# A change to a kernel

A Trainium2 kernel in raw Bass. Each change is traced through the code before it is run; then its result is given, and at the end why.

## The inputs

From the reference program:

~~~python
kernel_name = 'mk_adaln_d1_jaxref_r8_e93e4c'
_drawn_inputs = setup_inputs
def setup_inputs(seed: int=0):
    np.random.seed(seed)
    _w = jnp.asarray
    def _L0_attn_setup():
        import jax, jax.numpy as jnp
        import numpy as np
        B, T, D = (4, 512, 128)
        EPS = 1e-06
        key = jax.random.key(seed)
        ks = jax.random.split(key, 9)
        s = 0.02
        f32 = jnp.float32
        return {'x_seq': jax.random.normal(ks[0], (B, T, D), f32), 'W_q': jax.random.normal(ks[1], (D, D), f32) * s, 'b_q': jax.random.normal(ks[2], (D,), f32) * s, 'W_k': jax.random.normal(ks[3], (D, D), f32) * s, 'b_k': jax.random.normal(ks[4], (D,), f32) * s, 'W_v': jax.random.normal(ks[5], (D, D), f32) * s, 'b_v': jax.random.normal(ks[6], (D,), f32) * s, 'W_a': jax.random.normal(ks[7], (D, D), f32) * s, 'b_a': jax.random.normal(ks[8], (D,), f32) * s}
    _L0_attn_in = _L0_attn_setup()
    def _L0_ffn_setup():
        import jax, jax.numpy as jnp
        import numpy as np
        B, S, D, H, E, K = (4, 128, 128, 256, 8, 2)
        key = jax.random.key(seed)
        ks = jax.random.split(key, 5)
        s = 0.02
        return {'x': jax.random.normal(ks[0], (B, S, D), jnp.float32), 'W1': jax.random.normal(ks[1], (E, H, D), jnp.float32) * s, 'b1': jnp.zeros((E, H), jnp.float32), 'W2': jax.random.normal(ks[2], (E, D, H), jnp.float32) * s, 'b2': jnp.zeros((E, D), jnp.float32), 'Wg': jax.random.normal(ks[3], (E, D), jnp.float32) * s, 'bg': jnp.zeros((E,), jnp.float32)}
    _L0_ffn_in = _L0_ffn_setup()
    _L0_c = _w((lambda *s: np.random.randn(*s).astype(np.float32) * 0.05)(16, 128))
    _L0_wmod = _w((lambda *s: np.random.randn(*s).astype(np.float32) * 0.05)(128, 6 * 128) * 128 ** (-0.5))
    _d = {'L0_attn_x_seq': _L0_attn_in['x_seq'], 'L0_attn_W_q': _L0_attn_in['W_q'], 'L0_attn_b_q': _L0_attn_in['b_q'], 'L0_attn_W_k': _L0_attn_in['W_k'], 'L0_attn_b_k': _L0_attn_in['b_k'], 'L0_attn_W_v': _L0_attn_in['W_v'], 'L0_attn_b_v': _L0_attn_in['b_v'], 'L0_attn_W_a': _L0_attn_in['W_a'], 'L0_attn_b_a': _L0_attn_in['b_a'], 'L0_ffn_W1': _L0_ffn_in['W1'], 'L0_ffn_b1': _L0_ffn_in['b1'], 'L0_ffn_W2': _L0_ffn_in['W2'], 'L0_ffn_b2': _L0_ffn_in['b2'], 'L0_ffn_Wg': _L0_ffn_in['Wg'], 'L0_ffn_bg': _L0_ffn_in['bg'], 'L0_c': _L0_c, 'L0_wmod': _L0_wmod}
    _x0 = _d['L0_attn_x_seq']
    _d['L0_attn_x_seq'] = jax.random.normal(jax.random.fold_in(jax.random.key(seed), 1), (16, 256, 128), dtype=_x0.dtype)
    del _x0
    return _d
def setup_inputs(seed=0):
    import zlib
    import numpy as np
    out = dict(_drawn_inputs(seed))
    spreads = {'L0_ffn_b1': (0.0, 0.8), 'L0_ffn_b2': (0.0, 0.456), 'L0_ffn_bg': (0.0, 0.717)}
    factors = {'L0_attn_W_q': 8.0,
     'L0_attn_b_q': 48.165,
     'L0_attn_W_k': 8.0,
     'L0_attn_b_k': 60.669,
     'L0_attn_W_v': 6.253,
     'L0_attn_b_v': 8.0,
     'L0_attn_W_a': 8.0,
     'L0_attn_b_a': 8.0,
     'L0_ffn_W1': 7.168,
     'L0_ffn_W2': 5.469,
     'L0_ffn_Wg': 3.318}
    for name, (base, spread) in spreads.items():
        noise = np.random.default_rng([zlib.crc32(name.encode()), seed]).standard_normal(out[name].shape)
        drawn = base * np.exp(spread * noise) if base else spread * noise
        out[name] = jnp.asarray(drawn.astype(out[name].dtype))
    for name, factor in factors.items():
        out[name] = (out[name] * factor).astype(out[name].dtype)
    return out
~~~

## The kernel

This version passes the check below. Parts that the changes do not touch are left out, as marked.

~~~python
from contextlib import ExitStack
import concourse.bass as bass
from concourse import mybir
F32 = mybir.dt.float32
F32R = mybir.dt.float32r
ALU = mybir.AluOpType
ACT = mybir.ActivationFunctionType
AX = mybir.AxisListType
P = 128
B, S, D = 16, 256, 128
E, H = 8, 256
HB = H // P
T = B * S
TG = 4 * P
G = T // TG
J = TG // P
BG = TG // S
JB = S // P
VW = D + 4
SEQUENCES = [slice(b * S, (b + 1) * S) for b in range(BG)]
WARM_START, WARM_SPLIT, WARM_DECAY, WARM_MASK, WARM_NORM, WARM_H2, WARM_H2_LOW = 13, 6, 8, 8, 40, 8, 3
COLUMNS = B + 3 + E * HB + E
SC = S + P
LN_EPS = 1e-5
DEN_EPS = 1e-6
LOG_EPS = 1e-6
A_LEAST = -69.0
G_LEAST = 0.25
def adaln_block(nc, x, w_att, columns, rows, w1t, w2t, b2, wmod, out, gate_rows):
    ctx = ExitStack()
    with ctx:
        def sb(name, shape, dt=F32):
            return ctx.enter_context(nc.sbuf_tensor(name, shape, dt))
        def sem(name):
            return ctx.enter_context(nc.semaphore(name))
        x_all = sb("x_all", [P, G * J, D])
        gates = sb("gates", [P, B, 2, D])
        mod = sb("mod", [P, 4, B])
        watt = sb("watt", [P, 4, D])
        watt_hi = sb("watt_hi", [P, 3, D], F32R)
        watt_lo = sb("watt_lo", [P, 3, D], F32R)
        w1 = sb("w1", [P, E * H])
        w1_hi = sb("w1_hi", [P, E * H], F32R)
        w1_lo = sb("w1_lo", [P, E * H], F32R)
        w2 = sb("w2", [P, E, HB, D])
        column_data = sb("column_data", [P, COLUMNS])
        row_data = sb("row_data", [P, D + E])
        c_in, bqka, b1, wg = (column_data[:, i:j] for i, j in ((0, B), (B, B + 3), (B + 3, B + 3 + E * HB),
                                                                (B + 3 + E * HB, COLUMNS)))
        bv, bgate = row_data[:, 0:D], row_data[:, D:D + E]
        b2d = sb("b2d", [P, J, D])
        b2_halves = sb("b2_halves", [P, J, D], F32R)
        ident = sb("ident", [P, P])
        causal = sb("causal", [P, SC])
        before = sb("before", [P, E, E])
        half_power = sb("half_power", [P, J])
        carrier = sb("carrier", [P, 1])
        log_bias = sb("log_bias", [P, 1])
        c_exp = sb("c_exp", [P, B])
        c_den = sb("c_den", [P, B])
# ... lines 61 to 113 left out
        comb_halves = sb("comb_halves", [P, 2, J, 2, E])
        combT = sb("combT", [P, P], F32R)
        relu = sb("relu", [P, 2, HB, TG])
        acc = sb("acc", [P, J, D])
        scaled = sb("scaled", [P, J, D])
        def bank(name):
            return ctx.enter_context(nc.psum_tensor(name, [P, 512], F32))
        z_ps = [bank("z0"), bank("z1")]
        y_ps = [bank("y0"), bank("y1")]
        bank_a, bank_b, bank_c, bank_d = bank("bank_a"), bank("bank_b"), bank("bank_c"), bank("bank_d")
        def halves_of(ps):
            return [ps[:, b * S:(b + 1) * S] for b in range(BG)]
        FIRST_XN1 = [bank_a[:, 0:S], bank_c[:, 0:S]]
        FIRST_A = [bank_b[:, 0:S], y_ps[1][:, 0:S]]
        FIRST_XN2 = [bank_b[:, 0:S], bank_c[:, 0:S]]
        def needed(g, b, apart):
            return BG * g + (b + 1 if apart else BG)
        in_columns, in_rows, in_wmod_a, in_wmod_b, in_x0, in_watt, in_b2, in_w1, in_w2, in_rest = (
            sem(n) for n in ("in_columns", "in_rows", "in_wmod_a", "in_wmod_b", "in_x0", "in_watt", "in_b2", "in_w1", "in_w2", "in_rest"))
        ident_made, pool_step, pool_const, b2_zero, v_ones = (sem(n) for n in ("ident_made", "pool_step", "pool_const", "b2_zero", "v_ones"))
        c_exp_done, silu_done, mod_mm, gate_mm, mod_ready, g_taken, gate_step, g_ready, g_stored, g_loaded = (
            sem(n) for n in ("c_exp_done", "silu_done", "mod_mm", "gate_mm", "mod_ready", "g_taken", "gate_step", "g_ready",
                             "g_stored", "g_loaded"))
        g0_loaded = sem("g0_loaded")
        watt_split, w1_high, w1_split, once_step = sem("watt_split"), sem("w1_high"), sem("w1_split"), sem("once_step")
        var1, rstd1, xn1, xn1_T, h1_act, h1_split = (
            sem(n) for n in ("var1", "rstd1", "xn1", "xn1_T", "h1_act", "h1_split"))
        a_mm, k_mm, q_mm, v_mm = sem("a_mm"), sem("k_mm"), sem("q_mm"), sem("v_mm")
        a_clamped, a_exp_done, a_logs, log_g_done, decay_done = (
            sem(n) for n in ("a_clamped", "a_exp_done", "a_logs", "log_g_done", "decay_done"))
        k_done, q_done, v_done, wk_done = sem("k_done"), sem("q_done"), sem("v_done"), sem("wk_done")
        s_mm, s_masked, av_mm = sem("s_mm"), sem("s_masked"), sem("av_mm")
        var2, rstd2, xn2, xn2_T, h2_act, h2_split = (
            sem(n) for n in ("var2", "rstd2", "xn2", "xn2_T", "h2_act", "h2_split"))
        logits_mm, gap_done, gap_exp, comb_done, comb_T, combT_done, b2_mm = (
            sem(n) for n in ("logits_mm", "gap_done", "gap_exp", "comb_done", "comb_T", "combT_done", "b2_mm"))
        z_mm, relu_done, y_mm, acc_step, acc_free, result, stored = (
            sem(n) for n in ("z_mm", "relu_done", "y_mm", "acc_step", "acc_free", "result", "stored"))
        mod_taken, mod_late, v_gated, x2_kept, norm_step = (sem(n) for n in ("mod_taken", "mod_late", "v_gated", "x2_kept", "norm_step"))
        in_x1, halved, b2_split, last_rows, last_step = (
            sem(n) for n in ("in_x1", "halved", "b2_split", "last_rows", "last_step"))
        att_step, route_step, rank_done, comb1_done = (
            sem(n) for n in ("att_step", "route_step", "rank_done", "comb1_done"))
        B2_AFTER = 5
        ACC_STEPS = E * J + 1
        def acc_steps(e):
            return (e + 1) * J + (e > B2_AFTER)
        x_dram = x.rearrange("(n p) d -> p n d", p=P)
        out_dram = out.rearrange("(n p) d -> p n d", p=P)
        def split_w1_low(engine, i):
            cols = slice(i * E * H // 4, (i + 1) * E * H // 4)
            engine.tensor_tensor(w1_lo[:, cols], w1[:, cols], w1_hi[:, cols].bitcast(F32),
                                 ALU.subtract).then_inc(w1_split, 1)
        block = ctx.enter_context(nc.Block())
        @block.sync
        def _(sp):
            sp.dma_start(x_all[:, 0:J, :], x_dram[:, 0:J, :]).then_inc(in_x0, 16)
            sp.dma_start(watt[:].rearrange("p m n -> p (m n)"), w_att).then_inc(in_watt, 16)
            sp.dma_start(x_all[:, J:2 * J, :], x_dram[:, J:2 * J, :]).then_inc(in_x1, 16)
            sp.dma_start(w1[:], w1t).then_inc(in_w1, 16)
            sp.dma_start(w2[:].rearrange("p e h n -> p (e h n)"), w2t).then_inc(in_w2, 16)
            sp.wait_ge(b2_zero, 1)
            for j in range(J):
                for row in (2 * E * j, P // 2 + 2 * E * j):
                    sp.dma_start(b2d[row:row + 2 * E, j, :], b2).then_inc(in_b2, 16)
            sp.wait_ge(g_ready, 1)
            sp.dma_start(gate_rows, g_out[:]).then_inc(g_stored, 16)
            sp.wait_ge(g_stored, 16)
            for some, loaded in ((slice(0, BG), g0_loaded), (slice(BG, B), g_loaded)):
                sp.dma_start(gates[:, some].rearrange("p b m n -> p (b m n)"),
                             gate_rows[some, :].rearrange("b n -> (b n)").partition_broadcast(P)).then_inc(loaded, 16)
                if some.start == 0:
                    sp.dma_start(x_all[:, 2 * J:G * J, :], x_dram[:, 2 * J:G * J, :]).then_inc(in_rest, 16)
            with sp.Fori(0, G - 1) as g:
                sp.wait_ge(result, g + 1)
                sp.dma_start(out_dram[:, bass.ts(g, J), :], x_all[:, bass.ts(g, J), :]).then_inc(stored, 16)
            for b in range(BG):
                rows = slice((G - 1) * J + b * JB, (G - 1) * J + (b + 1) * JB)
                sp.wait_ge(last_rows, b + 1)
                sp.dma_start(out_dram[:, rows, :], x_all[:, rows, :]).then_inc(stored, 16)
            sp.wait_ge(stored, 16 * (G - 1 + BG))
        @block.gpsimd
        def _(pool):
            nc.gpsimd.memset(ident[:], 1.0).then_inc(pool_step, 1)
            pool.wait_ge(pool_step, 1)
            nc.gpsimd.affine_select(out=ident[:], in_=ident[:], compare_op=ALU.is_equal, fill=0.0, base=0,
                                    pattern=[[1, P]], channel_multiplier=-1).then_inc(ident_made, 1)
            nc.gpsimd.memset(causal[:], 1.0).then_inc(pool_step, 1)
            nc.gpsimd.memset(before[:], 1.0).then_inc(pool_step, 1)
            nc.gpsimd.memset(half_power[:], -0.5).then_inc(pool_const, 1)
            nc.gpsimd.memset(log_bias[:], 1.0 + LOG_EPS).then_inc(pool_const, 1)
            nc.gpsimd.memset(v[:], 1.0).then_inc(v_ones, 1)
            nc.gpsimd.memset(scaled[:], 0.0).then_inc(acc_free, 1)
            nc.gpsimd.memset(b2d[:], 0.0).then_inc(b2_zero, 1)
            pool.wait_ge(pool_step, 3)
            for first in (0, S):
                nc.gpsimd.affine_select(out=causal[:, first:first + P], in_=causal[:, first:first + P],
                                        compare_op=ALU.is_ge, fill=0.0, base=0,
                                        pattern=[[1, P]], channel_multiplier=-1).then_inc(pool_const, 1)
            nc.gpsimd.affine_select(out=before[:], in_=before[:], compare_op=ALU.is_gt, fill=0.0, base=0,
                                    pattern=[[1, E], [-1, E]], channel_multiplier=0).then_inc(pool_const, 1)
            def rstd_of(g, var, var_ready, parts, power, rstd_done):
                for i in range(parts):
                    tiles = slice(i * J // parts, (i + 1) * J // parts)
                    pool.wait_ge(var_ready, parts * g + i + 1)
                    nc.gpsimd.tensor_tensor(power[:, tiles], var[:, tiles], half_power[:, tiles],
                                            ALU.pow).then_inc(rstd_done, 1)
            def gate_of(g, which):
                return gates[:, bass.ts(g, BG), which, :].unsqueeze(2).to_broadcast([P, BG, JB, D])
            def gate_v(g):
                for b in range(BG):
                    pool.wait_ge(v_done, BG * g + b + 1)
                    rows = v[:, b * JB:(b + 1) * JB, 0:D]
                    nc.gpsimd.tensor_tensor(rows, rows, gates[:, g * BG + b, 0, :].unsqueeze(1).to_broadcast([P, JB, D]),
                                            ALU.mult).then_inc(v_gated, 1)
            def finish(g):
                pool.wait_ge(x2_kept, g + 1)
                pool.wait_ge(acc_step, ACC_STEPS * (g + 1))
                nc.gpsimd.tensor_tensor(scaled[:].rearrange("p (b j) d -> p b j d", b=BG),
                                        acc[:].rearrange("p (b j) d -> p b j d", b=BG), gate_of(g, 1),
                                        ALU.mult).then_inc(acc_free, 1)
                pool.wait_ge(acc_free, g + 2)
                nc.gpsimd.tensor_tensor(x_all[:, bass.ts(g, J), :], scaled[:], x_all[:, bass.ts(g, J), :],
                                        ALU.add).then_inc(result, 1)
                pool.wait_ge(result, g + 1)
            def experts(g, following, preparing):
                if following:
                    gate_v(g + 1)
                if preparing:
                    rstd_of(g + 2, var_in, var1, 1, rstd_in, rstd1)
                if following:
                    rstd_of(g + 1, var_eps, var2, BG, rstd, rstd2)
                if following:
                    finish(g)
            pool.wait_ge(pool_const, 5)
            rstd_of(0, var_in, var1, 1, rstd_in, rstd1)
            pool.wait_ge(g0_loaded, 16)
            gate_v(0)
            rstd_of(1, var_in, var1, 1, rstd_in, rstd1)
            pool.wait_ge(w1_high, 1)
            split_w1_low(nc.gpsimd, 1)
            split_w1_low(nc.gpsimd, 2)
            rstd_of(0, var_eps, var2, BG, rstd, rstd2)
            split_w1_low(nc.gpsimd, 3)
            pool.wait_ge(g_loaded, 16)
            with pool.Fori(0, G - 2) as g:
                experts(g, True, True)
            experts(G - 2, True, False)
        @block.scalar
        def _(act):
            act.dma_start(column_data[:], columns).then_inc(in_columns, 16)
            act.dma_start(wm[:, 0:2, :].rearrange("p m n -> p (m n)"), wmod[:, 0:2 * D]).then_inc(in_wmod_a, 16)
            act.dma_start(wm[:, 2:6, :].rearrange("p m n -> p (m n)"), wmod[:, 2 * D:6 * D]).then_inc(in_wmod_b, 16)
            nc.scalar.preload_act_table_set("natural_log_exp_and_others")
            act.dma_start(row_data[:], rows.partition_broadcast(P)).then_inc(in_rows, 16)
            act.wait_ge(in_columns, 16)
            nc.scalar.activation(c_exp[:], c_in, ACT.Exp, scale=-1.0).then_inc(c_exp_done, 1)
            def modulate(g, dst, ready, places, apart, shift, done):
                for b in range(BG):
                    act.wait_ge(ready, needed(g, b, apart))
                    nc.scalar.activation(dst[:, b * S:(b + 1) * S], places[b], ACT.Identity,
                                         scale=mod_now[:, shift + 1, b:b + 1],
                                         bias=mod_now[:, shift, b:b + 1]).then_inc(done, 1)
            def h1_of(g, places, apart=False):
                act.wait_ge(mod_taken, g + 1)
                modulate(g, h1, xn1_T, places, apart, 0, h1_act)
            def a_of(g):
                for b, cols in enumerate(SEQUENCES):
                    act.wait_ge(a_clamped, BG * g + b + 1)
                    nc.scalar.activation(a_exp[:, cols], a_in[:, cols], ACT.Exp, scale=-1.0).then_inc(a_exp_done, 1)
                for b, cols in enumerate(SEQUENCES):
                    act.wait_ge(a_exp_done, BG * g + b + 1)
                    nc.scalar.activation(a_up[:, cols], a_exp[:, cols], ACT.Ln, scale=LOG_EPS,
                                         bias=log_bias[:]).then_inc(a_logs, 1)
                    nc.scalar.activation(a_down[:, cols], a_exp[:, cols], ACT.Ln, scale=1.0, bias=1.0).then_inc(a_logs, 1)
            def k_of(g):
                act.wait_ge(k_mm, g + 1)
                nc.scalar.activation(kT[:], bank_c[:], ACT.Relu, bias=bqka[:, 1:2]).then_inc(k_done, 1)
            def q_of(g):
                act.wait_ge(q_mm, g + 1)
                nc.scalar.activation(qT[:], bank_d[:], ACT.Relu, bias=bqka[:, 0:1]).then_inc(q_done, 1)
            def decay_of(g):
                for b, cols in enumerate(SEQUENCES):
                    act.wait_ge(log_g_done, BG * g + b + 1)
                    nc.scalar.activation(decay[:, cols], log_g[:, cols], ACT.Exp).then_inc(decay_done, 1)
            def h2_of(g, places, apart=False):
                modulate(g, h2, xn2_T, places, apart, 2, h2_act)
                nc.scalar.copy(x_all[:, bass.ts(g, J), :], x2[:]).then_inc(x2_kept, 1)
            def gap_of(g):
                act.wait_ge(gap_done, g + 1)
                nc.scalar.activation(p_gap[:], gap[:], ACT.Exp).then_inc(gap_exp, 1)
            def relu_of(g, e):
                for hb in range(HB):
                    act.wait_ge(z_mm, HB * (E * g + e) + hb + 1)
                    nc.scalar.activation(relu[:, e % 2, hb, :], z_ps[hb][:], ACT.Relu,
                                         bias=b1[:, HB * e + hb:HB * e + hb + 1]).then_inc(relu_done, 1)
            def experts(g, following):
                for e in range(E):
                    relu_of(g, e)
                    if e == 0:
                        gap_of(g)
                        if following:
                            h1_of(g + 1, halves_of(bank_a))
                    if following and e == 2:
                        a_of(g + 1)
                        k_of(g + 1)
                    if following and e == 3:
                        q_of(g + 1)
                        decay_of(g + 1)
                    if following and e == E - 1:
                        h2_of(g + 1, halves_of(bank_b))
# ... lines 325 to 331 left out
            act.wait_ge(in_w1, 16)
            nc.scalar.copy(w1_hi[:], w1[:]).then_inc(w1_high, 1)
            act.wait_ge(mod_late, 1)
            h2_of(0, FIRST_XN2, True)
# ... lines 336 to 338 left out
        ATT_STEPS = 3 * J + 3 * BG
        NORM_STEPS = 2 * J
        ROUTE_STEPS = J + 9
        @block.vector
        def _(dve):
            once = [0]
            def after_once(instruction):
                once[0] += 1
                instruction.then_inc(once_step, 1)
                dve.wait_ge(once_step, once[0])
            att_count, route_count = [0], [0]
            def att_signal(instruction):
                att_count[0] += 1
                instruction.then_inc(att_step, 1)
            def att_wait(g):
                dve.wait_ge(att_step, ATT_STEPS * g + att_count[0])
            def att_hold(g):
                att_wait(g)
                nc.vector.memset(carrier[:], 0.0)
            def route_signal(instruction):
                route_count[0] += 1
                instruction.then_inc(route_step, 1)
            def route_wait(g):
                dve.wait_ge(route_step, ROUTE_STEPS * g + route_count[0])
            def normalise(g, rows, at, mean_var, power, rstd_ready, parts, dst, done):
                for j in range(J):
                    if j % (J // parts) == 0:
                        dve.wait_ge(rstd_ready, parts * g + j * parts // J + 1)
                    nc.vector.tensor_scalar(dst[:, j, :], rows[:, at + j, :], mean_var[:, j, 0:1], power[:, j:j + 1],
                                            ALU.subtract, ALU.mult).then_inc(done, 1)
            def measure_in(g):
                for j in range(J):
                    nc.vector.bn_stats(stats_in[:, j, :], x_all[:, g * J + j, :]).then_inc(norm_step, 1)
                dve.wait_ge(norm_step, NORM_STEPS * g + J)
                nc.vector.memset(carrier[:], 0.0)
                for j in range(J):
                    nc.vector.bn_aggr(mv_in[:, j, :], stats_in[:, j, :]).then_inc(norm_step, 1)
                dve.wait_ge(norm_step, NORM_STEPS * (g + 1))
                nc.vector.tensor_scalar_add(var_in[:], mv_in[:, :, 1], LN_EPS).then_inc(var1, 1)
            def normalise_in(g):
                normalise(g, x_all, g * J, mv_in, rstd_in, rstd1, 1, xn_in, xn1)
            def take_mod(g):
                nc.vector.tensor_copy(mod_now[:], mod[:, :, bass.ts(g, BG)]).then_inc(mod_taken, 1)
            def split_h1(g):
                att_count[0] = 0
                for b, cols in enumerate(SEQUENCES):
                    dve.wait_ge(h1_act, BG * g + b + 1)
                    att_signal(nc.vector.tensor_copy(h1_hi[:, cols], h1[:, cols]))
                    att_wait(g)
                    nc.vector.tensor_tensor(h1_lo[:, cols], h1[:, cols], h1_hi[:, cols].bitcast(F32),
                                            ALU.subtract).then_inc(h1_split, 1)
            def clamp_a(g, places, apart=False):
                for b, cols in enumerate(SEQUENCES):
                    dve.wait_ge(a_mm, needed(g, b, apart))
                    nc.vector.tensor_scalar(a_in[:, cols], places[b], bqka[:, 2:3], A_LEAST, ALU.add,
                                            ALU.max).then_inc(a_clamped, 1)
            def v_of(g):
                dve.wait_ge(v_mm, g + 1)
                for b in range(BG):
                    rows = slice(b * JB, (b + 1) * JB)
                    nc.vector.tensor_tensor(v[:, rows, 0:D], bank_a[:].rearrange("p (j d) -> p j d", j=J)[:, rows, :],
                                            bv.unsqueeze(1).to_broadcast([P, JB, D]), ALU.add).then_inc(v_done, 1)
            def sum_logs(g):
                for b in range(BG):
                    dve.wait_ge(a_logs, 2 * (BG * g + b + 1))
                    back = slice(b * S + S - 1, b * S - 1 if b else None, -1)
                    nc.vector.tensor_tensor_scan(log_g[:, back], a_up[:, back], a_down[:, back], 0.0,
                                                 ALU.add, ALU.subtract).then_inc(log_g_done, 1)
            def decay_k(g):
                dve.wait_ge(k_done, g + 1)
                for b, cols in enumerate(SEQUENCES):
                    dve.wait_ge(decay_done, BG * g + b + 1)
                    nc.vector.tensor_tensor(wkT[:, cols], kT[:, cols], decay[:, cols], ALU.mult).then_inc(wk_done, 1)
            def mask_scores(g):
                for b, ps in enumerate((bank_b, bank_c)):
                    dve.wait_ge(s_mm, BG * g + b + 1)
                    nc.vector.tensor_tensor(scores[:, b, :], ps[:, 0:SC], causal[:], ALU.mult).then_inc(s_masked, 1)
            def add_attention(g):
                if not isinstance(g, int) or g > 0:
                    dve.wait_ge(x2_kept, g)
                x2_step = []
                for b, ps in enumerate((bank_d, bank_a)):
                    tiles = slice(b * JB, (b + 1) * JB)
                    dve.wait_ge(av_mm, BG * g + b + 1)
                    att_signal(nc.vector.tensor_scalar_add(
                        den[:, tiles], ps[:].rearrange("p (j n) -> p j n", j=JB)[:, :, D], DEN_EPS))
                    att_wait(g)
                    att_signal(nc.vector.reciprocal(rden[:, tiles], den[:, tiles]))
                    att_wait(g)
                    for j in range(JB):
                        t = b * JB + j
                        att_signal(nc.vector.scalar_tensor_tensor(
                            out=x2[:, t, :], in0=ps[:, j * S:j * S + D], scalar=rden[:, t:t + 1],
                            in1=x_all[:, g * J + t, :], op0=ALU.mult, op1=ALU.add))
                        x2_step.append(att_count[0])
                for b in range(BG):
                    tiles = slice(b * JB, (b + 1) * JB)
                    for j in range(b * JB, (b + 1) * JB):
                        dve.wait_ge(att_step, ATT_STEPS * g + x2_step[j])
                        att_signal(nc.vector.bn_stats(stats[:, j, :], x2[:, j, :]))
                    att_hold(g)
                    for j in range(b * JB, (b + 1) * JB):
                        att_signal(nc.vector.bn_aggr(mv[:, j, :], stats[:, j, :]))
                    att_wait(g)
                    nc.vector.tensor_scalar_add(var_eps[:, tiles], mv[:, tiles, 1], LN_EPS).then_inc(var2, 1)
                assert att_count[0] == ATT_STEPS, att_count
            def normalise_x2(g):
                normalise(g, x2, 0, mv, rstd, rstd2, BG, xn, xn2)
            def split_h2(g):
                for b, cols in enumerate(SEQUENCES):
                    dve.wait_ge(h2_act, BG * g + b + 1)
                    nc.vector.tensor_copy(h2_hi[:, cols], h2[:, cols]).then_inc(h2_split, 1)
                    dve.wait_ge(h2_split, 2 * (BG * g + b) + 1)
                    nc.vector.tensor_tensor(h2_lo[:, cols], h2[:, cols], h2_hi[:, cols].bitcast(F32),
                                            ALU.subtract).then_inc(h2_split, 1)
            def route(g):
                route_count[0] = 0
# ... lines 456 to 464 left out
                route_wait(g)
                nc.vector.tensor_tensor(gap[:], top[:, :, 1], top[:, :, 0], ALU.subtract).then_inc(gap_done, 1)
                route_signal(nc.vector.tensor_tensor(
                    equal[:], equal[:], before[:].unsqueeze(1).to_broadcast([P, J, E, E]), ALU.mult))
# ... lines 469 to 491 left out
            def split_comb(g):
                nc.vector.tensor_copy(comb_hi[:], comb[:]).then_inc(halved, 1)
                dve.wait_ge(halved, 3 * g + 1)
                hi, whole = (c.unsqueeze(1).to_broadcast([P, 2, J, E]) for c in (comb_hi[:].bitcast(F32), comb[:]))
                nc.vector.tensor_copy(comb_halves[:, :, :, 0, :], hi).then_inc(halved, 1)
                nc.vector.tensor_tensor(comb_halves[:, :, :, 1, :], whole, hi, ALU.subtract).then_inc(halved, 1)
            def copy_combT(g):
                dve.wait_ge(comb_T, g + 1)
                nc.vector.tensor_copy(combT[:], bank_c[:, 0:P]).then_inc(combT_done, 1)
# ... lines 501 to 518 left out
            def add_b2(g):
                dve.wait_ge(b2_mm, g + 1)
                dve.wait_ge(acc_step, ACC_STEPS * g + acc_steps(B2_AFTER))
                nc.vector.tensor_tensor(acc[:].rearrange("p j d -> p (j d)"), bank_c[:],
                                        acc[:].rearrange("p j d -> p (j d)"), ALU.add).then_inc(acc_step, 1)
            def experts(g, following, preparing):
                if following:
                    take_mod(g + 1)
                route(g)
                if following:
                    split_h1(g + 1)
                add_expert(g, 0)
                if following:
                    clamp_a(g + 1, halves_of(bank_b))
                add_expert(g, 1)
                if following:
                    v_of(g + 1)
                if preparing:
                    measure_in(g + 2)
                if following:
                    sum_logs(g + 1)
                if preparing:
                    normalise_in(g + 2)
                if following:
                    decay_k(g + 1)
                add_expert(g, 2)
                dve.wait_ge(comb_done, g + 1)
                split_comb(g)
                if following:
                    mask_scores(g + 1)
                add_expert(g, 3)
                if following:
                    add_attention(g + 1)
                add_expert(g, 4)
                if following:
                    normalise_x2(g + 1)
                copy_combT(g)
                add_expert(g, 5)
                add_b2(g)
                if following:
                    split_h2(g + 1)
                add_expert(g, 6)
                add_expert(g, 7)
            def finish_last():
# ... lines 563 to 566 left out
                for b in range(BG):
                    rows = slice(b * JB, (b + 1) * JB)
                    both = slice(g * J + b * JB, g * J + (b + 1) * JB)
                    dve.wait_ge(acc_step, ACC_STEPS * g + acc_steps(E - 1) - J + (b + 1) * JB)
                    nc.vector.tensor_tensor(scaled[:, rows, :], acc[:, rows, :],
                                            gates[:, g * BG + b, 1, :].unsqueeze(1).to_broadcast([P, JB, D]),
                                            ALU.mult).then_inc(last_step, 1)
                    dve.wait_ge(last_step, b + 1)
                    nc.vector.tensor_tensor(x_all[:, both, :], scaled[:, rows, :], x_all[:, both, :],
                                            ALU.add).then_inc(last_rows, 1)
            def take_modulation(i):
                dve.wait_ge(mod_mm, i + 1)
                mod_ps = z_ps[0][:, 2 * i * B:2 * (i + 1) * B].rearrange("p (m b) -> p m b", m=2)
                nc.vector.tensor_copy(mod[:, 2 * i, :], mod_ps[:, 0, :]).then_inc(mod_ready, 1)
                nc.vector.tensor_scalar_add(mod[:, 2 * i + 1, :], mod_ps[:, 1, :], 1.0).then_inc(mod_ready, 1)
                dve.wait_ge(mod_ready, 2 * (i + 1))
            dve.wait_ge(in_x0, 16)
            measure_in(0)
            dve.wait_ge(c_exp_done, 1)
            after_once(nc.vector.tensor_scalar_add(c_den[:], c_exp[:], 1.0))
            after_once(nc.vector.reciprocal(c_rec[:], c_den[:]))
            nc.vector.tensor_tensor(c_silu[:], c_in, c_rec[:], ALU.mult).then_inc(silu_done, 1)
            normalise_in(0)
            take_modulation(0)
            nc.vector.tensor_copy(mod_now[:, 0:2, :], mod[:, 0:2, 0:BG]).then_inc(mod_taken, 1)
            dve.wait_ge(in_watt, 16)
            after_once(nc.vector.tensor_copy(watt_hi[:], watt[:, 0:3, :]))
            nc.vector.tensor_tensor(watt_lo[:], watt[:, 0:3, :], watt_hi[:].bitcast(F32),
                                    ALU.subtract).then_inc(watt_split, 1)
            split_h1(0)
            dve.wait_ge(g_taken, 2)
            nc.vector.tensor_scalar(g_sign[:], g_raw[:], 0.0, 2.0, ALU.is_ge, ALU.mult).then_inc(gate_step, 1)
            nc.vector.tensor_scalar_max(g_mag[:], g_abs[:], G_LEAST).then_inc(gate_step, 1)
            dve.wait_ge(gate_step, 2)
            nc.vector.scalar_tensor_tensor(out=g_out[:], in0=g_sign[:], scalar=-1.0, in1=g_mag[:],
                                           op0=ALU.add, op1=ALU.mult).then_inc(g_ready, 1)
            clamp_a(0, FIRST_A, True)
            take_modulation(1)
            nc.vector.tensor_copy(mod_now[:, 2:4, :], mod[:, 2:4, 0:BG]).then_inc(mod_late, 1)
            dve.wait_ge(k_mm, 1)
            nc.vector.tensor_scalar(kT[:], bank_c[:], bqka[:, 1:2], 0.0, ALU.add, ALU.max).then_inc(k_done, 1)
            dve.wait_ge(q_mm, 1)
            nc.vector.tensor_scalar(qT[:], bank_d[:], bqka[:, 0:1], 0.0, ALU.add, ALU.max).then_inc(q_done, 1)
            sum_logs(0)
            decay_k(0)
            dve.wait_ge(in_rows, 16)
            dve.wait_ge(v_ones, 1)
            v_of(0)
            dve.wait_ge(pool_const, 5)
            mask_scores(0)
            dve.wait_ge(in_x1, 16)
            measure_in(1)
            add_attention(0)
            normalise_x2(0)
            dve.wait_ge(w1_high, 1)
            split_w1_low(nc.vector, 0)
            normalise_in(1)
            split_h2(0)
            dve.wait_ge(in_b2, 16 * 2 * J)
            after_once(nc.vector.tensor_copy(b2_halves[:], b2d[:]))
            nc.vector.tensor_tensor(b2_halves[P // 2:], b2d[P // 2:], b2_halves[P // 2:].bitcast(F32),
                                    ALU.subtract).then_inc(b2_split, 1)
            dve.wait_ge(in_rest, 16)
            with dve.Fori(0, G - 2) as g:
                experts(g, True, True)
            experts(G - 2, True, False)
            experts(G - 1, False, False)
            finish_last()
        @block.tensor
        def _(pe):
            def mm(dst, lhsT, rhs, start=True, stop=True):
                return nc.tensor.matmul(dst, lhsT, rhs, start=start, stop=stop)
            def in_halves(dst, w_hi, w_lo, m_hi, m_lo):
                mm(dst, w_hi, m_hi, stop=False)
                mm(dst, w_hi, m_lo, start=False, stop=False)
                return mm(dst, w_lo, m_hi, start=False)
            def transpose_rows(g, rows, ready, places, done):
                for b in range(BG):
                    pe.wait_ge(ready, J * g + (b + 1) * JB)
                    for j in range(JB):
                        last = nc.tensor.transpose(places[b][:, j * P:(j + 1) * P], rows[:, b * JB + j, :], ident[:])
                    last.then_inc(done, 1)
            def a_and_k(g, places):
                for b in range(BG):
                    cols = slice(b * S, (b + 1) * S)
                    pe.wait_ge(h1_split, BG * g + b + 1)
                    in_halves(places[b], watt_hi[:, 2, :], watt_lo[:, 2, :], h1_hi[:, cols], h1_lo[:, cols]).then_inc(a_mm, 1)
                in_halves(bank_c[:], watt_hi[:, 1, :], watt_lo[:, 1, :], h1_hi[:], h1_lo[:]).then_inc(k_mm, 1)
            def v_of(g):
                for j in range(J):
                    last = mm(bank_a[:, j * D:(j + 1) * D], h1[:, j * P:(j + 1) * P], watt[:, 3, :])
                last.then_inc(v_mm, 1)
            def q_of(g):
                in_halves(bank_d[:], watt_hi[:, 0, :], watt_lo[:, 0, :], h1_hi[:], h1_lo[:]).then_inc(q_mm, 1)
            def scores_of(g):
                pe.wait_ge(q_done, g + 1)
                for b, ps in enumerate((bank_b, bank_c)):
                    t0 = b * S
                    pe.wait_ge(wk_done, BG * g + b + 1)
                    mm(ps[:, 0:S], wkT[:, t0:t0 + P], qT[:, t0:t0 + S])
                    mm(ps[:, S:SC], wkT[:, t0 + P:t0 + S], qT[:, t0 + P:t0 + S]).then_inc(s_mm, 1)
            def values_of(g):
                for b, ps in enumerate((bank_d, bank_a)):
                    pe.wait_ge(v_gated, BG * g + b + 1)
                    pe.wait_ge(s_masked, BG * g + b + 1)
                    mm(ps[:, 0:D + 1], scores[:, b, 0:P], v[:, b * JB, 0:D + 1])
                    mm(ps[:, S:S + D + 1], scores[:, b, P:S], v[:, b * JB, 0:D + 1], stop=False)
                    mm(ps[:, S:S + D + 1], scores[:, b, S:SC], v[:, b * JB + 1, 0:D + 1],
                       start=False).then_inc(av_mm, 1)
            def logits_of(g):
                pe.wait_ge(h2_act, BG * (g + 1))
                if not isinstance(g, int) or g > 0:
                    pe.wait_ge(acc_step, ACC_STEPS * (g - 1) + acc_steps(B2_AFTER) + 1)
                for j in range(J):
                    last = mm(bank_c[:, j * E:(j + 1) * E], h2[:, j * P:(j + 1) * P], wg)
                last.then_inc(logits_mm, 1)
            def transpose_comb(g):
                pe.wait_ge(halved, 3 * (g + 1))
                nc.tensor.transpose(bank_c[:, 0:P], comb_halves[:].rearrange("p r j h e -> p (r j h e)"),
                                    ident[:]).then_inc(comb_T, 1)
            def b2_of(g):
                pe.wait_ge(combT_done, g + 1)
                pe.wait_ge(b2_split, 1)
                mm(bank_c[:], combT[:], b2_halves[:].rearrange("k j d -> k (j d)")).then_inc(b2_mm, 1)
            def hidden(g, e):
                for hb in range(HB):
                    if e > 0:
                        pe.wait_ge(relu_done, HB * (E * g + e - 1) + hb + 1)
                    w = slice((HB * e + hb) * P, (HB * e + hb + 1) * P)
                    in_halves(z_ps[hb][:], w1_hi[:, w], w1_lo[:, w], h2_hi[:], h2_lo[:]).then_inc(z_mm, 1)
            def expert_out(g, e):
                pe.wait_ge(relu_done, HB * (E * g + e) + HB)
                if e >= 2:
                    pe.wait_ge(acc_step, ACC_STEPS * g + acc_steps(e - 2))
                else:
                    pe.wait_ge(gap_done, g + 1)
                for j in range(J):
                    for hb in range(HB):
                        last = mm(y_ps[e % 2][:, j * D:(j + 1) * D], relu[:, e % 2, hb, j * P:(j + 1) * P],
                                  w2[:, e, hb, :], start=hb == 0, stop=hb == HB - 1)
                last.then_inc(y_mm, 1)
            def experts(g, following):
                hidden(g, 0)
                if following:
                    transpose_rows(g + 1, xn_in, xn1, halves_of(bank_a), xn1_T)
                hidden(g, 1)
                expert_out(g, 0)
                hidden(g, 2)
                if following:
                    a_and_k(g + 1, halves_of(bank_b))
                expert_out(g, 1)
                hidden(g, 3)
                if following:
                    v_of(g + 1)
                    q_of(g + 1)
                expert_out(g, 2)
                hidden(g, 4)
                expert_out(g, 3)
                if following:
                    scores_of(g + 1)
                hidden(g, 5)
                if following:
                    values_of(g + 1)
                expert_out(g, 4)
                hidden(g, 6)
                transpose_comb(g)
                expert_out(g, 5)
                hidden(g, 7)
                b2_of(g)
                if following:
                    transpose_rows(g + 1, xn, xn2, halves_of(bank_b), xn2_T)
                expert_out(g, 6)
                expert_out(g, 7)
                if following:
                    logits_of(g + 1)
                    pe.wait_ge(h2_split, 2 * BG * (g + 2))
            def keep_warm(count):
                for _ in range(count):
                    nc.tensor.transpose(z_ps[1][:, 0:P], ident[:], ident[:])
            pe.wait_ge(ident_made, 1)
            keep_warm(WARM_START)
            def modulation(places, chunks):
                for place, chunk in zip(places, chunks):
                    last = mm(z_ps[0][:, place * B:(place + 1) * B], wm[:, chunk, :], c_silu[:])
                last.then_inc(mod_mm, 1)
            pe.wait_ge(in_wmod_a, 16)
            pe.wait_ge(silu_done, 1)
            modulation((0, 1), (0, 1))
            transpose_rows(0, xn_in, xn1, FIRST_XN1, xn1_T)
            pe.wait_ge(in_wmod_b, 16)
            pe.wait_ge(mod_ready, 2)
            modulation((2, 3), (3, 4))
            for i, chunk in enumerate((2, 5)):
                last = mm(y_ps[0][0:B, i * D:(i + 1) * D], c_silu[:], wm[:, chunk, :])
            last.then_inc(gate_mm, 1)
            keep_warm(WARM_SPLIT)
            pe.wait_ge(watt_split, 1)
            a_and_k(0, FIRST_A)
            q_of(0)
            v_of(0)
            keep_warm(WARM_DECAY)
            scores_of(0)
            keep_warm(WARM_MASK)
            values_of(0)
            keep_warm(WARM_NORM)
            transpose_rows(0, xn, xn2, FIRST_XN2, xn2_T)
            keep_warm(WARM_H2)
            pe.wait_ge(in_columns, 16)
            logits_of(0)
            keep_warm(WARM_H2_LOW)
            pe.wait_ge(h2_split, 2 * BG)
            pe.wait_ge(w1_split, 4)
            pe.wait_ge(in_w2, 16)
            with pe.Fori(0, G - 1) as g:
                experts(g, True)
            experts(G - 1, False)
def kernel(**inputs):
    import numpy as np
    import concourse.bacc as bacc
    from concourse.bass_utils import run_bass_kernel_spmd
    def a(name):
        return np.asarray(inputs["L0_" + name])
    arrays = {
        "x": a("attn_x_seq").reshape(T, D),
        "w_att": np.concatenate([a(f"attn_W_{m}").T for m in "qkav"], axis=1),
        "columns": np.concatenate([a("c").T, np.stack([a(f"attn_b_{m}") for m in "qka"], axis=1),
                                   a("ffn_b1").reshape(E * HB, P).T, a("ffn_Wg").T], axis=1),
        "rows": np.concatenate([a("attn_b_v"), a("ffn_bg")]),
        "w1t": a("ffn_W1").transpose(2, 0, 1).reshape(D, E * H),
        "w2t": a("ffn_W2").reshape(E, D, HB, P).transpose(3, 0, 2, 1).reshape(P, E * HB * D),
        "b2": np.concatenate([a("ffn_b2")] * 2),
        "wmod": a("wmod"),
    }
    arrays = {name: np.ascontiguousarray(value) for name, value in arrays.items()}
    nc = bacc.Bacc("TRN2", target_bir_lowering=False, num_devices=1)
    args = {name: nc.dram_tensor(f"{name}_dram", value.shape, F32, kind="ExternalInput").ap()
            for name, value in arrays.items()}
    out = nc.dram_tensor("out_dram", (T, D), F32, kind="ExternalOutput").ap()
    gate_rows = nc.dram_tensor("gate_rows", (B, 2 * D), F32, kind="Internal").ap()
    adaln_block(nc, out=out, gate_rows=gate_rows, **args)
    got = run_bass_kernel_spmd(nc, [{f"{name}_dram": value for name, value in arrays.items()}], core_ids=[0])
    return got.results[0]["out_dram"].reshape(B, S, D)
~~~

## The check

Each version is built for the chip and then run in the instruction-level simulator with its race detector on. The run must end, and the outputs must be finite and agree with the reference within bounds. A version can fail by a data race, a semaphore race, a deadlock, NaN or inf, wrong values, a read of memory that it has not written, or a refusal by the build. The simulator fills memory that was never written with NaN and refuses most reads of bytes that still belong to an earlier tile.

## Change 1, to the kernel above

~~~diff
--- before.py
+++ after.py
@@ -18,7 +18,7 @@
 JB = S // P
 VW = D + 4
 SEQUENCES = [slice(b * S, (b + 1) * S) for b in range(BG)]
-WARM_START, WARM_SPLIT, WARM_DECAY, WARM_MASK, WARM_NORM, WARM_H2, WARM_H2_LOW = 13, 6, 8, 8, 40, 8, 3
+WARM_START, WARM_SPLIT, WARM_DECAY, WARM_MASK, WARM_NORM, WARM_H2, WARM_H2_LOW = 15, 0, 8, 8, 36, 8, 0
 COLUMNS = B + 3 + E * HB + E
 SC = S + P
 LN_EPS = 1e-5
@@ -150,8 +150,8 @@
         z_mm, relu_done, y_mm, acc_step, acc_free, result, stored = (
             sem(n) for n in ("z_mm", "relu_done", "y_mm", "acc_step", "acc_free", "result", "stored"))
         mod_taken, mod_late, v_gated, x2_kept, norm_step = (sem(n) for n in ("mod_taken", "mod_late", "v_gated", "x2_kept", "norm_step"))
-        in_x1, halved, b2_split, last_rows, last_step = (
-            sem(n) for n in ("in_x1", "halved", "b2_split", "last_rows", "last_step"))
+        in_x1, halved, b2_high, b2_split, last_rows, last_step = (
+            sem(n) for n in ("in_x1", "halved", "b2_high", "b2_split", "last_rows", "last_step"))
         att_step, route_step, rank_done, comb1_done = (
             sem(n) for n in ("att_step", "route_step", "rank_done", "comb1_done"))
         B2_AFTER = 5
@@ -160,10 +160,6 @@
             return (e + 1) * J + (e > B2_AFTER)
         x_dram = x.rearrange("(n p) d -> p n d", p=P)
         out_dram = out.rearrange("(n p) d -> p n d", p=P)
-        def split_w1_low(engine, i):
-            cols = slice(i * E * H // 4, (i + 1) * E * H // 4)
-            engine.tensor_tensor(w1_lo[:, cols], w1[:, cols], w1_hi[:, cols].bitcast(F32),
-                                 ALU.subtract).then_inc(w1_split, 1)
         block = ctx.enter_context(nc.Block())
         @block.sync
         def _(sp):
@@ -245,16 +241,27 @@
                     rstd_of(g + 1, var_eps, var2, BG, rstd, rstd2)
                 if following:
                     finish(g)
+            def low_of_w1(i):
+                cols = slice(i * E * H // 4, (i + 1) * E * H // 4)
+                nc.gpsimd.tensor_tensor(w1_lo[:, cols], w1[:, cols], w1_hi[:, cols].bitcast(F32),
+                                        ALU.subtract).then_inc(w1_split, 1)
             pool.wait_ge(pool_const, 5)
             rstd_of(0, var_in, var1, 1, rstd_in, rstd1)
             pool.wait_ge(g0_loaded, 16)
             gate_v(0)
+            pool.wait_ge(w1_high, 1)
+            low_of_w1(0)
             rstd_of(1, var_in, var1, 1, rstd_in, rstd1)
-            pool.wait_ge(w1_high, 1)
-            split_w1_low(nc.gpsimd, 1)
-            split_w1_low(nc.gpsimd, 2)
+            low_of_w1(1)
             rstd_of(0, var_eps, var2, BG, rstd, rstd2)
-            split_w1_low(nc.gpsimd, 3)
+            low_of_w1(2)
+            low_of_w1(3)
+            pool.wait_ge(in_b2, 16 * 2 * J)
+            nc.gpsimd.tensor_copy(b2_halves[:], b2d[:]).then_inc(b2_high, 1)
+            pool.wait_ge(b2_high, 1)
+            nc.gpsimd.tensor_tensor(b2_halves[P // 2:], b2d[P // 2:], b2_halves[P // 2:].bitcast(F32),
+                                    ALU.subtract).then_inc(b2_split, 1)
+            pool.wait_ge(b2_split, 1)
             pool.wait_ge(g_loaded, 16)
             with pool.Fori(0, G - 2) as g:
                 experts(g, True, True)
@@ -263,8 +270,8 @@
         def _(act):
             act.dma_start(column_data[:], columns).then_inc(in_columns, 16)
             act.dma_start(wm[:, 0:2, :].rearrange("p m n -> p (m n)"), wmod[:, 0:2 * D]).then_inc(in_wmod_a, 16)
+            nc.scalar.preload_act_table_set("natural_log_exp_and_others")
             act.dma_start(wm[:, 2:6, :].rearrange("p m n -> p (m n)"), wmod[:, 2 * D:6 * D]).then_inc(in_wmod_b, 16)
-            nc.scalar.preload_act_table_set("natural_log_exp_and_others")
             act.dma_start(row_data[:], rows.partition_broadcast(P)).then_inc(in_rows, 16)
             act.wait_ge(in_columns, 16)
             nc.scalar.activation(c_exp[:], c_in, ACT.Exp, scale=-1.0).then_inc(c_exp_done, 1)
@@ -618,14 +625,8 @@
             measure_in(1)
             add_attention(0)
             normalise_x2(0)
-            dve.wait_ge(w1_high, 1)
-            split_w1_low(nc.vector, 0)
+            split_h2(0)
             normalise_in(1)
-            split_h2(0)
-            dve.wait_ge(in_b2, 16 * 2 * J)
-            after_once(nc.vector.tensor_copy(b2_halves[:], b2d[:]))
-            nc.vector.tensor_tensor(b2_halves[P // 2:], b2d[P // 2:], b2_halves[P // 2:].bitcast(F32),
-                                    ALU.subtract).then_inc(b2_split, 1)
             dve.wait_ge(in_rest, 16)
             with dve.Fori(0, G - 2) as g:
                 experts(g, True, True)
@@ -689,6 +690,8 @@
                 pe.wait_ge(b2_split, 1)
                 mm(bank_c[:], combT[:], b2_halves[:].rearrange("k j d -> k (j d)")).then_inc(b2_mm, 1)
             def hidden(g, e):
+                if e % 2 == 0:
+                    pe.wait_ge(w1_split, e // 2 + 1)
                 for hb in range(HB):
                     if e > 0:
                         pe.wait_ge(relu_done, HB * (E * g + e - 1) + hb + 1)
@@ -775,7 +778,6 @@
             logits_of(0)
             keep_warm(WARM_H2_LOW)
             pe.wait_ge(h2_split, 2 * BG)
-            pe.wait_ge(w1_split, 4)
             pe.wait_ge(in_w2, 16)
             with pe.Fori(0, G - 1) as g:
                 experts(g, True)
~~~

### Trace

1. Hunks in order.
 - Warm-up counts: `WARM_SPLIT` 6→0, `WARM_H2_LOW` 3→0, `WARM_NORM` 40→36, `WARM_START` 13→15. They touch z_ps[1][:, 0:P] only.
 - New semaphore `b2_high`.
 - `split_w1_low` is removed, replaced by `low_of_w1` on gpsimd: w1, w1_hi, w1_lo, `w1_split`.
 - Pool prologue: `w1_high` wait moved ahead of `rstd_of(1, ...)`, all four quarters on Pool, and b2_halves now made there.
 - Scalar queue: table preload placed before the second wmod DMA.
 - Vector prologue: quarter 0 and the b2 split removed, `split_h2(0)` placed before `normalise_in(1)`.
 - Tensor: `pe.wait_ge(w1_split, 4)` replaced by a wait inside `hidden` for even e.

2. Warm-up. `keep_warm(0)` loops zero times and uses nothing afterwards. The transposes write bank z1 from the tensor engine; the next writer of z1 is `hidden(0, 0)` on the same engine, and the first reader (relu on ScalarE) waits on `z_mm`. Vector reads z_ps[0] in `take_modulation`, a different bank. Dropping transposes removes no wait. Closed.

3. Semaphores: one more name in a list of about a hundred; the Trainium skill gives 256 per NeuronCore. The tuple and the name list both gained `b2_high` in third place, so no name shifts onto another semaphore.

4. Does each quarter match the experts that read it? `cols = slice(i * E * H // 4, ...)` gives 8*256/4 = 512 columns: i=0 is 0:512, i=3 is 1536:2048. `hidden(g, e)` uses w = (2e+hb)*128, two slices per expert, so expert e uses 256e to 256e+256. Experts 0,1 use quarter 0; 2,3 quarter 1; 4,5 quarter 2; 6,7 quarter 3. Waits: e=0 → 1, e=2 → 2, e=4 → 3, e=6 → 4. Odd e follows its even neighbour on the same queue. The quarters match.

5. Can a count be met by the wrong increment? All four increments of `w1_split` now come from Pool, in order 0,1,2,3; the Vector increment is gone. The PSUM page of the Trainium skill gives GpSimdE a strict FIFO queue, and its GPSIMD page has an instruction complete only once all eight cores are done, each core going through its share in order. So quarter i+1 cannot complete before quarter i, and count n means quarters 0 to n-1. In the loop for g=1 up to G-2=6 and in the tail g=7, the semaphore stays at 4; nothing clears it, so the waits pass.

6. Does the tensor engine still know w1_hi is written? ScalarE does `act.wait_ge(in_w1, 16)` then the whole copy with `w1_high`. Pool does `pool.wait_ge(w1_high, 1)` before quarter 0, and the tensor engine's first wait on `w1_split` comes after that. This orders w1's DMA, w1_hi and w1_lo. `in_w2` is still waited for.

7. Does the earlier `w1_high` wait close a cycle? Pool now needs `w1_high` before producing `rstd1` = 2. The scalar lines 325 to 331 before the copy are left out. However, the old vector stream waited for `w1_high` before `normalise_in(1)`, the sole printed waiter for rstd1 = 2. If the unchanged scalar lines needed anything after that point, the old stream could not have finished. Everything vector does earlier (measure_in(1), add_attention(0)) does not need rstd1 = 2.
 - `gate_v(0)` still precedes the new wait, so `v_gated` = 2 feeds `values_of(0)` and add_attention(0).
 - `rstd_of(1)` waits var1 ≥ 2, given by measure_in(1), which precedes add_attention(0).
 - `rstd_of(0, var_eps, ...)` waits var2 ≥ 1 and 2, from add_attention(0), then rstd2 lets normalise_x2(0) go.
 No cycle.

8. Vector reorder. `split_h2(0)` waits h2_act 1 and 2. These come from `h2_of(0)` after `mod_late` and xn2_T; xn2_T comes from `transpose_rows(0, xn, xn2, ...)`, which waits xn2 = 2 and 4 from normalise_x2(0), earlier on vector. None needs normalise_in(1). Then `normalise_in(1)` waits rstd1 ≥ 2 and writes xn_in, whose old reader, the group-0 transpose, finished before h1_act, which `split_h1(0)` waited for. Its reads of mv_in were settled by the norm_step wait in measure_in(1). The tensor engine's group-1 transpose waits xn1 ≥ 6 and 8, so the later position only delays it.
 Could rstd_in be overwritten under normalise_in(1)? Pool's `rstd_of(2, ...)` waits var1 ≥ 3, from measure_in(2) behind it on vector's strict FIFO queue. Safe.

9. Waits lost on vector: `w1_high`, `in_b2`, 128, and the `once_step` wait of the removed `after_once`. Vector no longer reads w1, w1_hi or b2d in printed lines, and w1_lo and b2_halves have no vector writer. Its reuse of mod_now in `take_mod(1)` needs ScalarE's h2 reads done; `split_h2(0)` waits for h2_act = 2. Nothing relied on them.

10. b2 on Pool. b2d is zeroed by Pool (`b2_zero`), and sync waits for it before eight DMAs of 16 each. Pool waits 16*2*4 = 128, the full total, so every row has landed. sync issues these DMAs ahead of its `g_ready` wait, so no cycle. Copy → `b2_high` 1 → `pool.wait_ge(b2_high, 1)` → in-place subtract on partitions 64:128 → `b2_split`. The wait orders the read after write. The tensor engine waits `b2_split` ≥ 1 in `b2_of`, which also covers partitions 0:64 through `b2_high`. The Pool prologue waits on nothing from the loop, so `b2_of(0)` is reached.

11. Operand legality. All are SBUF; Pool touches no PSUM. Pool already wrote F32R with tensor_tensor into w1_lo; tensor_copy into F32R is new for Pool. The skill lists `tensor_copy` among Pool's operations; it does not say how Pool rounds to F32R. Could that spoil values? The low half is b2d minus the high half as stored, so high plus low rebuilds b2 either way; at worst the matmul sees a less precise b2. Shapes: [128, 4, 128] both sides, and [64, 4, 128] for the subtract. Starting at partition 64, all three operands share the same start. No failure follows.

12. Lost transitive knowledge on the tensor engine: it formerly entered the loop with w1_split = 4, behind rstd2 work. It overwrites no memory that Pool reads, since Pool has no PSUM access. Its PSUM reuse rests on `h2_split` = 4, still waited for: vector's last reads of bank_d and bank_a in add_attention(0) precede it, and `logits_of` waits h2_act before reusing bank_c.

13. Scalar hunk: the second wmod DMA has its own `in_wmod_b` wait on the tensor engine; issuing it after the preload alters only time.

14. Weighing. The parts of add_expert, route and finish_last left out are untouched. The riskiest new access is the tensor engine's read of w1_lo by quarter; `pe.wait_ge(w1_split, e // 2 + 1)` with a single in-order incrementer closes it. The F32R copy on Pool is the remaining uncertainty, for the build. The forecast is a pass.

Verdict before the run: it passes the check (chance of passing: 91 in 100).

### Result

The version passed the check.

## Why change 1 passed

A near version failed with a data race:

~~~text
RaceCondition: Serialization hazard (Pool instruction with Q7 core 0 reading SBUF partitions 64-79 then Pool instruction with Q7 core 4 reading SBUF partitions 64-79): the earlier instruction is Pool instruction #29 and engine Pool is only synchronized with Pool instructions through #28 when the current instruction issues; two Q7 cores both reading, or both writing, the same 16 SBUF partitions at the same time can corrupt data and hang the Pool engine (seen on trn2 hardware). Make the Pool engine wait for the earlier instruction's completion before it issues the current one.
Earlier instruction:
[cut]
~~~

From that version to this one:

~~~diff
--- before.py
+++ after.py
@@ -262,4 +262,5 @@
             nc.gpsimd.tensor_tensor(b2_halves[P // 2:], b2d[P // 2:], b2_halves[P // 2:].bitcast(F32),
                                     ALU.subtract).then_inc(b2_split, 1)
+            pool.wait_ge(b2_split, 1)
             pool.wait_ge(g_loaded, 16)
             with pool.Fori(0, G - 2) as g:
~~~

The place most likely to break is the new Pool subtract on `b2_halves[P // 2:]`. It starts at partition 64. By the message, Q7 core 0 then reads partitions 64-79, because cores are counted from the operand's start partition. In a Pool instruction that starts at partition 0, core 4 has those partitions. Two cores may then read the same 16 partitions at once, and the message calls this a hazard seen on trn2. The Trainium skill's GPSIMD page gives the basis: consecutive Pool instructions are no barrier between cores.

The subtract therefore needs a completion wait on both sides. `pool.wait_ge(b2_high, 1)` separates it from the full-height `tensor_copy` before it. `pool.wait_ge(b2_split, 1)` separates it from what follows.

The near version differs only by lacking that last wait, and it failed with core 0 first and core 4 second, which fits a start-64 instruction followed by a start-0 one. The message is cut, so the pair is likely the subtract and the first `tensor_tensor` of `gate_v(1)`. The waits on `g_loaded` and `v_done` between them count other work and do not show that the subtract completed. In the kernel before the change this subtract ran on VectorE, so no Pool neighbour arose.

The trace in hindsight. The forecast was right. Steps 4 to 6 settle the quartered `w1_split` waits, and step 10 the order of copy and subtract. The gap is an omission: step 10 credits `pool.wait_ge(b2_high, 1)` only with ordering a read after a write, step 11 notes the start at partition 64 only as shared by all three operands, and the added `pool.wait_ge(b2_split, 1)` is not examined in any step. Step 14 named the `w1_lo` read as riskiest, while the near run broke on the Pool partitions. The pass settles the doubt about `tensor_copy` into F32R for the build and the simulator. Step 7 leaned on scalar lines left out, arguing from the earlier passing order.

To carry over. When work moves to Pool on operands that start at a partition other than 0, check that Pool waits for completion between that instruction and each neighbouring Pool instruction that touches the same partitions from another start.
